# A change to a kernel

A Trainium2 kernel in raw Bass. Each change is traced through the code before it is run; then its result is given, and at the end why.

## The inputs

From the reference program:

~~~python
kernel_name = 'mk_vit_tower_cls_d2_tok_img1024_r4_af2195'
~~~

The reference program's inputs, by name, type and shape:

~~~text
x: float32 [32, 3, 96, 96]
cls_tok: float32 [1, 1, 256]
L0_tok_W: float32 [768, 256]
L0_tok_b: float32 [256]
L0_attn_Wq: float32 [256, 256]
L0_attn_bq: float32 [256]
L0_attn_Wk: float32 [256, 256]
L0_attn_bk: float32 [256]
L0_attn_Wv: float32 [256, 256]
L0_attn_bv: float32 [256]
L0_attn_dist_emb: float32 [511, 16]
L0_attn_Wo: float32 [256, 256]
L0_attn_bo: float32 [256]
L0_attn_ln_gamma: float32 [256]
L0_attn_ln_beta: float32 [256]
L0_ffn_ln1_g: float32 [256]
L0_ffn_ln1_b: float32 [256]
L0_ffn_ln2_g: float32 [256]
L0_ffn_ln2_b: float32 [256]
L0_ffn_Wq: float32 [256, 256]
L0_ffn_bq: float32 [256]
L0_ffn_Wk: float32 [256, 256]
L0_ffn_bk: float32 [256]
L0_ffn_Wv: float32 [256, 256]
L0_ffn_bv: float32 [256]
L0_ffn_Wo: float32 [256, 256]
L0_ffn_bo: float32 [256]
L0_ffn_Wr: float32 [256, 8]
L0_ffn_br: float32 [8]
L0_ffn_e_w1: float32 [8, 256, 1024]
L0_ffn_e_b1: float32 [8, 1024]
L0_ffn_e_w2: float32 [8, 1024, 256]
L0_ffn_e_b2: float32 [8, 256]
L1_attn_Wq: float32 [256, 256]
L1_attn_bq: float32 [256]
L1_attn_Wk: float32 [256, 256]
L1_attn_bk: float32 [256]
L1_attn_Wv: float32 [256, 256]
L1_attn_bv: float32 [256]
L1_attn_Wo: float32 [256, 256]
L1_attn_bo: float32 [256]
L1_attn_m: float32 [16]
L1_ffn_qw: float32 [256, 256]
L1_ffn_qb: float32 [256]
L1_ffn_kw: float32 [256, 64]
L1_ffn_kb: float32 [64]
L1_ffn_vw: float32 [256, 64]
L1_ffn_vb: float32 [64]
L1_ffn_ow: float32 [256, 256]
L1_ffn_ob: float32 [256]
L1_ffn_gate_w: float32 [256, 8]
L1_ffn_w1: float32 [8, 256, 512]
L1_ffn_w2: float32 [8, 512, 256]
L1_ffn_norm1_w: float32 [256]
L1_ffn_norm2_w: float32 [256]
~~~

## The kernel

This version passes the check below. Parts that the changes do not touch are left out, as marked.

~~~python
from contextlib import ExitStack
import numpy as np
import concourse.bass as bass
from concourse import mybir
F32 = mybir.dt.float32
I32, U32 = mybir.dt.int32, mybir.dt.uint32
ALU = mybir.AluOpType
ACT = mybir.ActivationFunctionType
AX = mybir.AxisListType
IMAGES, PER = 32, 3
GROUPS = -(-IMAGES // PER)
PATCH, SIDE = 16, 6
SEQ = SIDE * SIDE + 1
TOK = PER * SEQ
E, HEADS, HD = 256, 16, 16
CT = E // 128
# ... lines 17 to 39 left out
COLS = ["a_bq", "a_bk", "a_bv", "f_g1", "f_b1", "f_g2", "f_b2", "f_bq", "f_bk", "f_bv",
# ... lines 41 to 43 left out
def build_tower(nc, A):
    ctx = ExitStack()
    with ctx:
# ... lines 47 to 50 left out
        bank = [ctx.enter_context(nc.psum_tensor(f"bank{i}", [128, 512], F32)) for i in range(8)]
# ... lines 52 to 54 left out
        causal = sb("causal", [TOK, SEQ])
        of_image = sb("of_image", [TOK, PER])
        same_head = sb("same_head", [128, 128])
        before = sb("before", [TOK, TOK])
# ... lines 59 to 115 left out
        DVE_LINKS = {"rel": 10, "causal": 7, "gqa": 8}
        POOL_LINKS = {"rel": 2, "causal": 2, "gqa": 2}
        def attention(tag, banks, same_buffers=None):
# ... lines 119 to 124 left out
            for n, shape in dict(
                    xin=[TOK, E], h0=[TOK, E], res=[TOK, E], hold=[TOK, E], work=[TOK, E], work2=[TOK, E],
# ... lines 127 to 133 left out
            for n in ("x3", "xin", "xT_psum", "xT", "qk_psum", "v_psum", "qT", "kT", "qM", "kB", "vB", "s_psum",
                      "shifted", "exped", "probs", "pT_psum", "pT", "c_psum", "cx", "cT_psum", "cT", "o_psum",
                      "stat", "rstd", "stat2", "rstd2", "in2", "bias_in", "done", "dve", "pool"):
                if (tag, n) not in (("rel", "in2"), ("causal", "qT")):
                    L["s_" + n] = sem(f"{tag}_{n}")
            return L
        a1 = attention("rel", bank[0:4])
        a2 = attention("causal", bank[4:8])
# ... lines 142 to 157 left out
        ln.update(xin=a1["xin"], hold=a1["hold"], xT=a1["xT"], q=a1["vB"], qT=a1["qT"], cT=a1["cT"],
                           sq=a1["sc"][:, 0:2 * E].rearrange("p (i e) -> p i e", i=2),
                           km=kb_flat[0:TOK, 0:PER * E].rearrange("p (j e) -> p j e", j=PER),
                           kv=kb_flat[:, PER * E:2 * PER * E].rearrange("p (c j d) -> p c j d", c=CT, j=PER))
# ... lines 162 to 179 left out
        s_nT_psum = sem("s_nT_psum")
# ... lines 181 to 228 left out
        causal_loads = [(mats[:, A_MATS:F_MATS], A["mats"][:, A_MATS:F_MATS]), (causal[:], A["c_causal"]),
# ... lines 230 to 373 left out
            for lo, hi in SPANS:
                sp.wait_ge(s_fin, hi)
                sp.dma_start(A["out"][:, lo * E:hi * E], H[:, lo * E:hi * E]).then_inc(s_out, 16)
            sp.wait_ge(s_out, 16 * len(SPANS))
        @block.tensor
        def _(pe):
            def transpose_in(L, n):
                pe.wait_ge(L["s_xin"], L["at"] + n + 1)
                for c in range(CT):
                    last = nc.tensor.transpose(L["b"][0][:, c * TOK:(c + 1) * TOK], L["xin"][:, c * 128:(c + 1) * 128],
                                               ident[0:TOK, 0:TOK])
                last.then_inc(L["s_xT_psum"], 1)
            def project(L, n, p):
                pe.wait_ge(L["s_xT"], L["at"] + n + 1)
                for w, dst in (("q", L["b"][1]), ("k", L["b"][2])):
                    for m in range(CT):
                        for c in range(CT):
                            last = nc.tensor.matmul(dst[:, m * TOK:(m + 1) * TOK],
                                                    mat(f"{p}_W{w}", c, m * 128, (m + 1) * 128), L["xT"][:, c, :],
                                                    start=(c == 0), stop=(c == CT - 1))
                last.then_inc(L["s_qk_psum"], 1)
            def project_values(L, n, p):
                pe.wait_ge(L["s_x3"], L["at"] + n + 1)
                for j in range(PER):
                    dst = (L["b"][0][0:TOK, j * E:(j + 1) * E] if j < 2 else L["b"][3][0:TOK, 0:E])
                    for c in range(CT):
                        last = nc.tensor.matmul(dst, L["x3"][:, c, j, :], mat(f"{p}_Wv", c), start=(c == 0), stop=(c == CT - 1))
                last.then_inc(L["s_v_psum"], 1)
            def scores(L, n):
                pe.wait_ge(L["s_qM"], L["at"] + n + 1)
                for c in range(CT):
                    pe.wait_ge(L["s_kB"], CT * (L["at"] + n) + c + 1)
                    for b, (lo, hi) in enumerate(((0, K0), (K0, SEQ))):
                        dst = L["b"][1 + b][0:TOK, 0:(hi - lo) * HEADS].rearrange("p (k h) -> p k h", h=HEADS)
                        for j in range(PER):
                            last = nc.tensor.matmul(dst[:, :, c * HC:(c + 1) * HC], L["qM"][:, c, j, :],
                                                    L["kB"][:, c, j * SEQ + lo:j * SEQ + hi, :],
                                                    start=(j == 0 and c == 0), stop=(j == PER - 1 and c == CT - 1),
                                                    skip_group_check=True)
                last.then_inc(L["s_s_psum"], 1)
            def transpose_probs(L, n):
                pe.wait_ge(L["s_probs"], L["at"] + n + 1)
                for t in range(CHUNKS):
                    w = min(HPC * SEQ, HS - t * HPC * SEQ)
                    dst = L["b"][0 if t < 3 else 3][0:w, (t % 3) * TOK:(t % 3 + 1) * TOK]
                    last = nc.tensor.transpose(dst, L["pr"][:, t * HPC * SEQ:t * HPC * SEQ + w], ident[0:TOK, 0:TOK])
                last.then_inc(L["s_pT_psum"], 1)
            def contexts(L, n):
                pe.wait_ge(L["s_pT"], L["at"] + n + 1)
                for j in range(PER):
                    dst = L["b"][1][0:SEQ, j * E:(j + 1) * E] if j < 2 else L["b"][2][0:SEQ, 0:E]
                    for t in range(CHUNKS):
                        h = min(HPC, HEADS - t * HPC)
                        at = t * HPC * HD
                        last = nc.tensor.matmul(dst[:, at:at + h * HD],
                                                L["pT"][0:h * SEQ, t, j * SEQ:(j + 1) * SEQ],
                                                L["vB"][0:h * SEQ, j, at:at + h * HD],
                                                start=True, stop=True)
                last.then_inc(L["s_c_psum"], 1)
            def transpose_ctx(L, n):
                pe.wait_ge(L["s_cx"], L["at"] + n + 1)
                carry_pe(L["b"][0])
                for c in range(CT):
                    for j in range(PER):
                        at = c * TOK + j * SEQ
                        last = nc.tensor.transpose(L["b"][0][:, at:at + SEQ], L["cx"][:, j, c * 128:(c + 1) * 128],
                                                   ident[0:SEQ, 0:SEQ])
                last.then_inc(L["s_cT_psum"], 1)
            def output(L, n, p):
                pe.wait_ge(L["s_cT"], L["at"] + n + 1)
                for c in range(CT):
                    last = nc.tensor.matmul(L["b"][3][0:TOK, 0:E], L["cT"][:, c, :], mat(f"{p}_Wo", c),
                                            start=(c == 0), stop=(c == CT - 1))
                last.then_inc(L["s_o_psum"], 1)
            def embed(n, first=False):
                pe.wait_ge(s_patch, 16 * (n + 1))
                if not first:
                    pe.wait_ge(a1["s_vB"], n)
                for k in range(PK):
                    last = nc.tensor.matmul(tokens_psum, patches[:, k, :], wtok[:, k, :],
# ... lines 454 to 462 stand in the diff
                        if u >= 2:
                            pe.wait_ge(s_qe, 6 * n + u - 1)
                        dst = a1["b"][1 + u % 2][0:TOK, 0:(hi - lo) * HEADS]
                        dst = dst.rearrange("p (r h) -> p r h", h=HEADS)
                        for c in range(CT):
                            last = nc.tensor.matmul(dst[:, :, c * HC:(c + 1) * HC], x[:, c, :],
                                                    table[:, lo:hi, :], start=(c == 0), stop=(c == CT - 1),
                                                    skip_group_check=True)
                        last.then_inc(s_qe_psum, 1)
            def router_T(L, n, s_in, src, s_psum):
                pe.wait_ge(s_in, L["at"] + n + 1)
                for c in range(CT):
                    last = nc.tensor.transpose(L["b"][0][:, c * TOK:(c + 1) * TOK], src[:, c * 128:(c + 1) * 128],
                                               ident[0:TOK, 0:TOK])
                last.then_inc(s_psum, 1)
            def router(logits_psum, n, s_T, dstT, w, s_logit):
                pe.wait_ge(s_T, n + 1)
                for c in range(CT):
                    last = nc.tensor.matmul(logits_psum, dstT[:, c, :], w[:, c, :],
                                            start=(c == 0), stop=(c == CT - 1))
                last.then_inc(s_logit, 1)
            def rank(M, part):
                lo, hi = PARTS[part]
                pe.wait_ge(M["s_chosen"], part + 1)
                def flat(x):
                    return x[:, lo:hi, :].rearrange("p g e -> p (g e)")
                dst = bank[0][0:TOK, lo * EXPERTS:hi * EXPERTS]
                nc.tensor.matmul(dst, before[:, :], flat(tmp8[1]), start=True, stop=False)
                last = nc.tensor.matmul(dst, ones[:, :], flat(tmp8[2]), start=False, stop=True)
                if part:
                    dst = bank[0][0:TOK, hi * EXPERTS:(hi + 1) * EXPERTS]
                    nc.tensor.matmul(dst, ones[:, :], flat(tmp8[1]), start=True, stop=False)
                    last = nc.tensor.matmul(dst, ones[:, :], flat(tmp8[2]), start=False, stop=True)
                last.then_inc(M["s_rank_psum"], 1)
            def first_layer(n, causal=True, last=False):
                m = n - 1
# ... lines 499 to 507 stand in the diff
                pe.wait_ge(s_qe, 6 * n + 6)
                scores(a1, n)
                if not last:
                    embed(n + 1)
# ... lines 512 to 530 stand in the diff
            pe.wait_ge(s_wtok, 16)
            embed(0, first=True)
            pe.wait_ge(s_const, 16 * N_CONST)
            transpose_in(a1, 0)
            project(a1, 0, "a")
            first_layer(0, causal=False)
            pe.wait_ge(s_rest, 16 * N_REST)
            with pe.Fori(1, GROUPS - 1) as n:
                first_layer(n)
            first_layer(GROUPS - 1, last=True)
            m = GROUPS - 1
            transpose_in(a2, m)
            project(a2, m, "f")
            rank(m0, 0)
            project_values(a2, m, "f")
            scores(a2, m)
            transpose_probs(a2, m)
            contexts(a2, m)
            transpose_ctx(a2, m)
            output(a2, m, "f")
            router_T(a2, m, a2["s_in2"], a2["work2"], s_nT_psum)
            router(logits0_psum, m, s_nT, nT, wr0, s_log)
            def experts(M):
                nf, width = M["nf"], M["width"]
                pe.wait_ge(M["s_plan"], 1)
                def down(u, f, b):
                    pe.wait_ge(M["s_act"], RING + u * nf + f + 1)
                    return nc.tensor.matmul(bank[5][:, 0:E], mid[:, f, :], down_of(M, b)[:, f * E:(f + 1) * E],
                                            start=(f == 0), stop=(f == nf - 1))
                def tail(u, b):
                    down(u, nf - 2, b)
                    down(u, nf - 1, b).then_inc(M["s_down"], 1)
                def tile(i, b, e, t, parity, u):
                    pe.wait_ge(M["s_x_rows"], 16 * (u + 1))
                    carry_pe(bank[4])
                    pe.wait_ge(M["s_x_T"], u + 1)
                    carry_pe(bank[4])
                    for c in range(CT):
                        last = nc.tensor.transpose(bank[4][:, c * TILE:(c + 1) * TILE],
                                                   x_rows[b][parity][:, c * 128:(c + 1) * 128], ident[:, :])
                    last.then_inc(M["s_xT_psum"], 1)
                    after_first(pe, i, b, t, lambda: tail(u - 1, (b - 1) % BUFS if is_first(t) else b))
                    if is_first(t):
                        pe.wait_ge(s_weights[b], weights_there(M, i, b))
                    pe.wait_ge(M["s_x_T"], u + 2)
                    for f in range(nf):
                        pe.wait_ge(M["s_act"], RING + u * nf + f - 3)
                        for c in range(CT):
                            at = c * width + f * 128
                            last = nc.tensor.matmul(bank[f % RING][:, 0:TILE], up_of(M, b)[:, at:at + 128], x_T[:, c, :],
                                                    start=(c == 0), stop=(c == CT - 1))
                        last.then_inc(M["s_up"], 1)
                        if f == 2:
                            pe.wait_ge(M["s_y"], u + 1)
                        if f >= 2:
                            down(u, f - 2, b)
                pe.sem_inc(M["s_xT_psum"], 2)
                pe.sem_inc(M["s_down"], 1)
                walk(pe, M, tile)
                tail(tiles_so_far(pe, M) - 1, (EXPERTS - 1) % BUFS)
            rank(m0, 1)
            experts(m0)
            def cos_block_1(n, first=False):
                if not first:
                    pe.wait_ge(ln["s_done"], n)
                pe.wait_ge(ln["s_xin"], n + 1)
                for c in range(CT):
                    last = nc.tensor.transpose(ln["b"][0][:, c * TOK:(c + 1) * TOK], ln["xin"][:, c * 128:(c + 1) * 128],
                                               ident[0:TOK, 0:TOK])
                last.then_inc(ln["s_xT_psum"], 1)
            def cos_block_2(n):
                pe.wait_ge(ln["s_xT"], n + 1)
                for i, w in enumerate("qkv"):
                    for c in range(CT):
                        last = nc.tensor.matmul(ln["b"][1 + i][0:TOK, 0:E], ln["xT"][:, c, :], mat(f"l_W{w}", c),
                                                start=(c == 0), stop=(c == CT - 1))
                last.then_inc(ln["s_qkv_psum"], 1)
            def cos_block_3(n):
                pe.wait_ge(ln["s_qn"], n + 1)
                for c in range(CT):
# ... lines 611 to 620 left out
            def cos_block_4(n):
                pe.wait_ge(ln["s_qT"], n + 1)
# ... lines 623 to 635 left out
            def gqa_router_T(m):
                pe.wait_ge(a3["s_x3"], a3["at"] + m + 2)
                router_T(a3, m, a3["s_in2"], a3["work2"], s_gT_psum)
# ... lines 639 to 641 left out
            def second_layer(n, gqa=True, last=False):
# ... lines 643 to 653 left out
                if gqa:
                    transpose_ctx(a3, m)
                    output(a3, m, "g")
# ... lines 657 to 679 left out
            output(a3, n, "g")
            router_T(a3, n, a3["s_in2"], a3["work2"], s_gT_psum)
# ... lines 682 to 685 left out
        def _(act):
# ... lines 687 to 703 left out
                        src[:, c * TOK:(c + 1) * TOK].rearrange("p (j k) -> p j k", k=SEQ)[:, :, None, :]
                        .to_broadcast([128, PER, HPC, SEQ]), ACT.Identity,
                        bias=col(p + "_b1", c), scale=col(p + "_g1", c))
                last.then_inc(L["s_x3"], 1)
            def own_rows(L):
                blocks = L["qM"][:].rearrange("p c j (i k) -> p c (j i) k", k=SEQ)
                return blocks[:, :, 0:PER * PER:PER + 1, :]
            def queries_keys(L, n, bq, bk):
                act.wait_ge(L["s_qk_psum"], L["at"] + n + 1)
                if L is a1:
                    for c in range(CT):
                        last = nc.scalar.activation(L["qT"][:, c, :], L["b"][1][:, c * TOK:(c + 1) * TOK], ACT.Identity,
                                                    bias=col(bq, c))
                    last.then_inc(L["s_qT"], 1)
                for c in range(CT):
                    nc.scalar.activation(L["kT"][:, c, :], L["b"][2][:, c * TOK:(c + 1) * TOK], ACT.Identity,
                                         bias=col(bk, c)).then_inc(L["s_kT"], 1)
                if L is not a1:
                    for c in range(CT):
                        last = nc.scalar.activation(own_rows(L)[:, c],
                                                    L["b"][1][:, c * TOK:(c + 1) * TOK].rearrange("p (j k) -> p j k", k=SEQ),
                                                    ACT.Identity, bias=col(bq, c))
                    last.then_inc(L["s_qM"], 1)
            def spread_queries(L, n):
                act.wait_ge(L["s_qT"], n + 1)
                nc.scalar.activation(own_rows(L), L["qT"][:].rearrange("p c (j k) -> p c j k", k=SEQ), ACT.Copy)\
                    .then_inc(L["s_qM"], 1)
            def exps(L, n):
                act.wait_ge(L["s_shifted"], L["at"] + n + 1)
                nc.scalar.activation(L["pr"][:].rearrange("p (h k) -> p k h", h=HEADS),
                                     L["sc"][:].rearrange("p (k h) -> p k h", h=HEADS), ACT.Exp, scale=HD ** -0.5)\
                    .then_inc(L["s_exped"], 1)
            def probs_T(L, n):
                act.wait_ge(L["s_pT_psum"], L["at"] + n + 1)
                full = HPC * SEQ
                nc.scalar.activation(L["pT"][0:full, 0:3, :].rearrange("p t q -> p (t q)"), L["b"][0][0:full, 0:3 * TOK], ACT.Copy)
                nc.scalar.activation(L["pT"][0:full, 3:5, :].rearrange("p t q -> p (t q)"), L["b"][3][0:full, 0:2 * TOK], ACT.Copy)
                nc.scalar.activation(L["pT"][0:SEQ, 5, :], L["b"][3][0:SEQ, 2 * TOK:3 * TOK], ACT.Copy)\
                    .then_inc(L["s_pT"], 1)
            def ctx_out(L, n):
                act.wait_ge(L["s_c_psum"], L["at"] + n + 1)
                nc.scalar.activation(L["cx"][:, 0:2, :].rearrange("p j e -> p (j e)"), L["b"][1][0:SEQ, 0:2 * E], ACT.Copy)
                nc.scalar.activation(L["cx"][:, 2, :], L["b"][2][0:SEQ, 0:E], ACT.Copy).then_inc(L["s_cx"], 1)
            def ctx_T(L, n, bv):
                act.wait_ge(L["s_cT_psum"], L["at"] + n + 1)
                for c in range(CT):
                    last = nc.scalar.activation(L["cT"][:, c, :], L["b"][0][:, c * TOK:(c + 1) * TOK], ACT.Identity,
                                                bias=col(bv, c))
                last.then_inc(L["s_cT"], 1)
            def distances(n):
                for i in range(2):
                    for part in range(3):
                        u = 3 * i + part
                        lo, hi = REL_CUTS[part], REL_CUTS[part + 1]
                        act.wait_ge(s_qe_psum, 6 * n + u + 1)
                        nc.scalar.activation(qe[:, i, lo * HEADS:hi * HEADS],
                                             a1["b"][1 + u % 2][0:TOK, 0:(hi - lo) * HEADS], ACT.Copy)\
                            .then_inc(s_qe, 1)
            def normed_T(n, first=False):
                act.wait_ge(s_nT_psum, n + 1)
                for c in range(CT):
                    last = nc.scalar.activation(nT[:, c, :], a2["b"][0][:, c * TOK:(c + 1) * TOK], ACT.Identity,
                                                bias=col("f_b2", c), scale=col("f_g2", c))
                last.then_inc(s_nT, 1)
                act.wait_ge(a2["s_in2"], n + 1)
                act.dma_start(X_dram[bass.ds(n * TOK, TOK)], a2["work2"][:]).then_inc(s_rows, 16)
                act.wait_ge(a2["s_done"], n + 1)
                act.dma_start(SUM_dram[bass.ds(n * TOK, TOK)], of_group(H, n)).then_inc(s_rows, 16)
            act.dma_start(LIST_dram[0], A["c_list0"]).then_inc(s_init, 16)
            act.dma_start(LIST_dram[1], A["c_list1"]).then_inc(s_init, 16)
            def first_layer(n, causal=True, last=False):
                m = n - 1
                queries_keys(a1, n, "a_bq", "a_bk")
                distances(n)
                spread_queries(a1, n)
                if causal:
                    copy_scaled(a2, m, "f")
                    queries_keys(a2, m, "f_bq", "f_bk")
                    exps(a2, m)
                    probs_T(a2, m)
# ... lines 784 to 798 stand in the diff
            first_layer(0, causal=False)
            with act.Fori(1, GROUPS - 1) as n:
                first_layer(n)
            first_layer(GROUPS - 1, last=True)
            def gate_exps(part):
                lo, hi = PARTS[part]
                act.wait_ge(s_shifted0, part + 1)
                nc.scalar.activation(tmp8[1][:, lo:hi, :], tmp8[0][:, lo:hi, :], ACT.Exp).then_inc(m0["s_exp"], 1)
            m = GROUPS - 1
            gate_exps(0)
            copy_scaled(a2, m, "f")
            queries_keys(a2, m, "f_bq", "f_bk")
            exps(a2, m)
            probs_T(a2, m)
            ctx_out(a2, m)
            ctx_T(a2, m, "f_bv")
            normed_T(m)
            gate_exps(1)
            def gelus(M, norm, bias):
                nf = M["nf"]
                act.sem_inc(M["s_act"], RING)
                act.wait_ge(M["s_plan"], 1)
                def tile(i, b, e, t, parity, u):
                    if is_first(t) and bias:
                        act.wait_ge(s_weights[b], weights_there(M, i, b))
                    act.wait_ge(M["s_xT_psum"], u + 3)
                    for c in range(CT):
                        kw = dict(bias=col("f_b2", c), scale=col("f_g2", c)) if norm else {}
                        last = nc.scalar.activation(x_T[:, c, :], bank[4][:, c * TILE:(c + 1) * TILE],
                                                    ACT.Identity if norm else ACT.Copy, **kw)
                    last.then_inc(M["s_x_T"], 1)
                    for f in range(nf):
                        act.wait_ge(M["s_up"], u * nf + f + 1)
                        kw = dict(bias=b_up[b][:, f:f + 1]) if bias else {}
                        nc.scalar.activation(mid[:, f, :], bank[f % RING][:, 0:TILE], ACT.Gelu, **kw)\
                            .then_inc(M["s_act"], 1)
                        if f == 2 and is_first(t):
                            def load_next():
                                act.wait_ge(M["s_down"], u + 1)
                                act.wait_ge(M["s_y"], u + 1)
                                load_expert(act, M, nc.s_assert_within(e + 2, 2, EXPERTS - 1), (b + 2) % BUFS)
                            if b == BUFS - 1:
                                load_next()
                            else:
                                with act.If(i < EXPERTS // BUFS):
                                    load_next()
                act.sem_inc(M["s_x_T"], 1)
                walk(act, M, tile)
            gelus(m0, True, True)
            nc.scalar.activation(inv_scale[:, 0, :], cols[:, COLS.index("l_m"), :], ACT.Sigmoid)\
                .then_inc(s_scale, 1)
            act.wait_ge(s_scale, 1)
            nc.scalar.activation(inv_scale[:, 1, :], inv_scale[:, 0, :], ACT.Exp, scale=-float(np.log(SEQ)))\
                .then_inc(s_scale, 1)
            def cos_1(n):
                act.wait_ge(ln["s_xT_psum"], n + 1)
                nc.scalar.activation(ln["xT"][:].rearrange("p c t -> p (c t)"), ln["b"][0][:, 0:CT * TOK], ACT.Copy)\
                    .then_inc(ln["s_xT"], 1)
            def cos_2(n):
                act.wait_ge(ln["s_qkv"], n + 1)
                nc.scalar.activation(ln["sq"][:], ln["q"][:, 0:2, :], ACT.Square).then_inc(ln["s_squares"], 1)
            def cos_3(n):
                act.wait_ge(ln["s_qT_psum"], n + 1)
                nc.scalar.activation(ln["qT"][:].rearrange("p c t -> p (c t)"), ln["b"][0][:, 0:CT * TOK], ACT.Copy)\
                    .then_inc(ln["s_qT"], 1)
            def cos_4(n):
                act.wait_ge(ln["s_cT_psum"], n + 1)
                nc.scalar.activation(ln["cT"][:].rearrange("p c t -> p (c t)"), ln["b"][3][:, 0:CT * TOK], ACT.Copy)\
                    .then_inc(ln["s_cT"], 1)
            def src_T(n):
                act.wait_ge(s_gT_psum, n + 1)
                nc.scalar.activation(gT[:].rearrange("p c t -> p (c t)"), a3["b"][0][:, 0:CT * TOK], ACT.Copy)\
                    .then_inc(s_gT, 1)
                act.wait_ge(a3["s_in2"], a3["at"] + n + 1)
                act.dma_start(X_dram[bass.ds(n * TOK, TOK)], a3["work2"][:]).then_inc(s_rows, 16)
                act.dma_start(SUM_dram[bass.ds(n * TOK, TOK)], a3["work2"][:]).then_inc(s_rows, 16)
            def second_layer(n, gqa=True, last=False):
                m = n - 1
                if gqa:
                    queries_keys(a3, m, "g_qb", "g_kb")
# ... lines 879 to 883 left out
                if gqa:
                    ctx_out(a3, m)
                    ctx_T(a3, m, "g_vb")
# ... lines 887 to 909 left out
            ctx_out(a3, m)
            ctx_T(a3, m, "g_vb")
# ... lines 912 to 915 left out
        def _(dve):
# ... lines 917 to 946 left out
            def keys(L, n):
                for c in range(CT):
                    dve.wait_ge(L["s_kT"], CT * (L["at"] + n) + c + 1)
# ... lines 950 to 961 left out
            def shift(L, n, extra):
                dve.wait_ge(L["s_s_psum"], L["at"] + n + 1)
                for b, (lo, hi) in enumerate(((0, K0), (K0, SEQ))):
# ... lines 965 to 969 left out
                    elif extra == "causal":
                        ins = nc.vector.tensor_tensor(o, s, causal[:, lo:hi, None].to_broadcast(
# ... lines 972 to 987 left out
            def rel_post(n):
# ... lines 989 to 995 left out
                link(a1, n, normed(a1["work2"][:], a1["work"][:], a1["mv2"][:, 0:1], a1["rs2"][:, 0:1]))
                link(a1, n, nc.vector.tensor_tensor(a1["work2"][:], a1["work2"][:], row("a_g"), ALU.mult))
                nc.vector.tensor_tensor(of_group(H, n), a1["work2"][:], a1["hold"][:], ALU.add).then_inc(a1["s_done"], 1)
# ... lines 999 to 1018 left out
            def causal_norm(n, first=False):
# ... lines 1020 to 1026 left out
                normed(a2["work2"][:], a2["work"][:], a2["mv2"][:, 0:1], a2["rs2"][:, 0:1]).then_inc(a2["s_in2"], 1)
                end_links(a2)
            def gqa_post(n):
# ... lines 1030 to 1039 left out
                nc.vector.scalar_tensor_tensor(a3["work2"][:], a3["work"][:], a3["rs2"][:, 0:1], row("g_n1"),
                                               ALU.mult, ALU.mult).then_inc(a3["s_in2"], 1)
            dve.wait_ge(s_const, 16 * N_CONST)
            def first_layer(n, causal=True, last=False):
                m = n - 1
                if causal:
# ... lines 1046 to 1048 left out
                if causal:
                    keys(a2, m)
                    values(a2, m)
                    shift(a2, m, "causal")
# ... lines 1053 to 1060 left out
                if causal:
# ... lines 1062 to 1067 left out
                if causal:
# ... lines 1069 to 1071 left out
            first_layer(0, causal=False)
# ... lines 1073 to 1208 left out
            shift(a2, m, "causal")
# ... lines 1210 to 1362 left out
        def _(pool):
# ... lines 1364 to 1474 left out
            def first_layer(n, causal=True, last=False):
                m = n - 1
                if causal:
                    causal_rstd(m)
                rel_biases(n)
                if causal:
# ... lines 1481 to 1484 left out
                if causal:
                    causal_rstd2(m)
                rel_rstd2(n)
                if causal:
# ... lines 1489 to 1493 left out
            first_layer(0, causal=False)
# ... lines 1495 to 1594 left out
    last = emb.shape[0] // 2
# ... lines 1596 to 1643 left out
~~~

## The check

Each version is built for the chip and then run in the instruction-level simulator with its race detector on. The run must end, and the outputs must be finite and agree with the reference within bounds. A version can fail by a data race, a semaphore race, a deadlock, NaN or inf, wrong values, a read of memory that it has not written, or a refusal by the build. The simulator fills memory that was never written with NaN and refuses most reads of bytes that still belong to an earlier tile.

## Change 1, to the kernel above

~~~diff
--- before.py
+++ after.py
@@ -454,9 +454,11 @@
                                             start=(k == 0), stop=(k == PK - 1))
                 last.then_inc(s_tok, 1)
             def distances(n):
-                pe.wait_ge(a1["s_qT"], n + 1)
-                pe.wait_ge(a1["s_kT"], CT * (n + 1))
                 for i, (x, table) in enumerate(((a1["qT"], relq), (a1["kT"], relk))):
+                    if i == 0:
+                        pe.wait_ge(a1["s_qT"], n + 1)
+                    else:
+                        pe.wait_ge(a1["s_kT"], CT * (n + 1))
                     for part in range(3):
                         u = 3 * i + part
                         lo, hi = REL_CUTS[part], REL_CUTS[part + 1]
@@ -499,9 +501,9 @@
                 distances(n)
                 if causal:
                     pe.wait_ge(a1["s_done"], n)
+                    transpose_in(a2, m)
                 project_values(a1, n, "a")
                 if causal:
-                    transpose_in(a2, m)
                     project(a2, m, "f")
                     project_values(a2, m, "f")
                     scores(a2, m)
@@ -512,19 +514,17 @@
                 if causal:
                     transpose_probs(a2, m)
                     contexts(a2, m)
+                    transpose_ctx(a2, m)
                 transpose_probs(a1, n)
                 if causal:
-                    transpose_ctx(a2, m)
+                    output(a2, m, "f")
                 contexts(a1, n)
                 if causal:
-                    output(a2, m, "f")
+                    router_T(a2, m, a2["s_in2"], a2["work2"], s_nT_psum)
                 transpose_ctx(a1, n)
                 output(a1, n, "a")
                 if not last:
                     transpose_in(a1, n + 1)
-                if causal:
-                    router_T(a2, m, a2["s_in2"], a2["work2"], s_nT_psum)
-                if not last:
                     project(a1, n + 1, "a")
                 if causal:
                     router(logits0_psum, m, s_nT, nT, wr0, s_log)
@@ -784,15 +784,14 @@
                 exps(a1, n)
                 if causal:
                     ctx_out(a2, m)
+                    ctx_T(a2, m, "f_bv")
                 probs_T(a1, n)
+                ctx_out(a1, n)
                 if causal:
-                    ctx_T(a2, m, "f_bv")
-                ctx_out(a1, n)
+                    normed_T(m)
                 ctx_T(a1, n, "a_bv")
                 if not last:
                     copy_scaled(a1, n + 1)
-                if causal:
-                    normed_T(m)
             act.wait_ge(s_const, 16 * N_CONST)
             act.wait_ge(s_zeroed, 1)
             copy_scaled(a1, 0)
~~~

### Trace

1. Hunks, in order.
 - `distances` (PE): the wait on `a1["s_kT"]` moves from before both tables to the start of `i == 1`. Touches `qT`, `kT`, a1's `b[1]` and `b[2]` (banks 1 and 2), `s_qT`, `s_kT`, `s_qe`.
 - PE `first_layer`: `transpose_in(a2, m)` moves ahead of `project_values(a1, n)`. Touches bank 4 and banks 0 and 3.
 - PE, later part: `transpose_ctx(a2)`, `output(a2)` and `router_T(a2)` each move earlier. Touches banks 4 and 7, `s_cx`, `s_cT`, `s_in2`, `s_nT_psum`.
 - ACT `first_layer`: `ctx_T(a2)` goes before `probs_T(a1)`, and `normed_T(m)` before `ctx_T(a1)`.

2. `distances`, PE side. TOK is 3*37 = 111. With n = 0, `i == 0` waits only for `s_qT` >= 1. The units are u = 0, 1, 2, with `dst = a1["b"][1 + u % 2][0:TOK, ...]`, so the banks are 1, 2, 1. The line `if u >= 2: pe.wait_ge(s_qe, 6 * n + u - 1)` adds nothing for u = 0 or u = 1. The question is who still uses banks 1 and 2 at that point.

3. Who fills them: `project(a1, 0, "a")` has `("q", L["b"][1]), ("k", L["b"][2])`, so bank 1 holds q and bank 2 holds k, each in columns 0 to 221. Who reads them: ACT's `queries_keys`. For a1 it first writes `qT` from `L["b"][1]` and does `last.then_inc(L["s_qT"], 1)`; only then come two activations that read `L["b"][2][:, c * TOK:(c + 1) * TOK]` into `kT`, each incrementing `s_kT`.

4. Unit u = 0 writes bank 1. Both bank 1 reads end before `s_qT` reaches 1, since ACT is a strict FIFO and the increment sits on the second one. That write is covered.

5. Unit u = 1 writes bank 2 with `start=(c == 0)`. Does any wait place it after the two `kT` activations? Its PE predecessors waited for `s_qT` >= 1, and for `s_xT` and earlier values in `project`. `s_qT` is raised before either `kT` activation runs. The old line `pe.wait_ge(a1["s_kT"], CT * (n + 1))`, here 2, stood before u = 0 and closed exactly this; it now executes only at u = 3. Nothing closes the gap.

6. Do the footprints meet? The write covers partitions 0 to 110, from column 0 for `(hi - lo) * HEADS` columns. The reads cover all 128 partitions, columns 0 to 221. `REL_CUTS` is left out, but any nonempty part covers columns 0 to 15, which the c = 0 read uses. Even with disjoint columns, the Trainium skill's PSUM page makes a TensorE write and a ScalarE read on one bank and quadrant at once a collision, with no arbitration.

7. A middle trip, n = 5: `s_qT` >= 6 is met after the q activations of trip 5, while `s_kT` is at least 10 from trip 4 and 12 is needed. Unit u = 1 has no wait on 12. The last trip, n = 10, is the same with 11, 20 and 22. The later wait at `i == 1` does protect the `kT` operand of u = 3 to 5, so only the bank 2 overwrite is exposed.

8. The moved `transpose_in(a2, m)`: it writes bank 4. The earlier reader is `normed_T(m - 1)`, and PE's `router` waited for `s_nT` before ending the previous trip. Its new neighbour writes banks 0 and 3. No conflict there. Its `s_xin` comes from lines left out.

9. Cross-engine order: PE runs `contexts(a2)`, `transpose_ctx(a2)`, `transpose_probs(a1)`, `output(a2)`, `contexts(a1)`, `router_T`, `transpose_ctx(a1)`. ACT runs `ctx_out(a2)`, `ctx_T(a2)`, `probs_T(a1)`, `ctx_out(a1)`, `normed_T`, `ctx_T(a1)`. Each ACT wait names a PE step issued earlier, and the reverse, so these two queues make no cycle.

10. `router_T` now needs `s_in2` before `output(a1, n)`. If DVE ran `rel_post(n)` ahead of `causal_norm(m)`, that would be a cycle. Those call lines are left out. Pool prints `causal_rstd2(m)` before `rel_rstd2(n)`, which speaks for causal first. Bank 4 is safe for `router_T`: `output(a2)` waited for `s_cT`, after ACT's `ctx_T` reads.

11. Forecast: the race of step 5 is met in the first group, before any causal step, and holds on every schedule because no semaphore orders the pair. A hang in the left-out DVE order ranks below it. The race detector should report PE's bank 2 write against ACT's `kT` reads.

Verdict before the run: it fails with a data race (chance of passing: 4 in 100).

### Result

The version failed with a data race.

~~~text
PsumBankConflict: PSUM bank conflict (core 0): PE WRITE(bank2) and the earlier Activation READ(bank2) both use PSUM bank 2, partitions 0-31, and nothing orders them: the earlier instruction is Activation instruction #8 and engine PE is only synchronized with Activation instructions through #6.
Prior Instruction I-3569 : ACT Activation out=[dt.float32@sb_rel_kT_set+111:[[222, 128], [1, 111]]] in=[dt.float32@bank2_set+111:[[512, 128], [1, 111]], dt.float32@sb_cols_set+3:[[28, 128], [1, 1]], 1, 0] func=ActivationFunctionType.Identity  update:S[rel_kT]++1
Current Instruction I-237 :  PE Matmult out=[dt.float32@bank2_set:[[512, 111], [16, 24], [1, 8]]] in=[dt.float32@sb_relq_set+200:[[584, 128], [1, 192]], dt.float32@sb_rel_qT_set:[[222, 128], [1, 111]]] start_tensor_calc=True stop_tensor_calc=False tile_size=(128, 128) tile_position=(0, 0) 
~~~

## Trying a fix

Step 5 found it: Activation #8 is the c = 1 read of bank 2 into kT at +111, PE is synchronized only through #6, the second qT activation, and I-237 is unit u = 1. The repair needs s_kT before that unit; u = 0 may keep its early start.

~~~diff
--- before.py
+++ after.py
@@ -458,8 +458,8 @@
                     if i == 0:
                         pe.wait_ge(a1["s_qT"], n + 1)
-                    else:
-                        pe.wait_ge(a1["s_kT"], CT * (n + 1))
                     for part in range(3):
                         u = 3 * i + part
+                        if u == 1:
+                            pe.wait_ge(a1["s_kT"], CT * (n + 1))
                         lo, hi = REL_CUTS[part], REL_CUTS[part + 1]
                         if u >= 2:
~~~

The wait for CT * (n + 1) now precedes the first write to bank 2, and being earlier in PE's queue it also covers the kT operand of u = 3 to 5. ACT raises s_kT before its own distances, so it adds no cycle. The remaining risk is hidden: the moved router_T, and normed_T's wait on a2's s_done, depend on a left-out DVE order that likely serves causal work first. Passing is more likely than not. Chance of passing: 77 in 100.

The patched version passed the check.

The run confirms that waiting for `s_kT` at `u == 1` removes the race, and it ends with the moved calls in place, which says nothing of a chip, where the patched version was not run. The patch cures the fault. It gives up only the overlap of u = 1 with the key copies; u = 0 keeps its early start. The forecast guessed at the left-out DVE order. No hunk was tested alone.

## Why change 1 failed

The deciding rule comes from the message and the Trainium skill's PSUM page: a TensorE write and a ScalarE read of one bank and quadrant must be ordered. Before the change both waits stood ahead of the loop, and the one for `s_kT` protected the bank as well as the operand. A chip would be exposed too (not run): overlapping accesses raise an error and spoil the reads, and the write replaces key columns not yet copied.

The trace in hindsight. Step 5 decided it: it placed the `s_kT` wait at u = 3 and found nothing between `s_qT` and the bank 2 write of u = 1. The recount agrees with steps 2 and 7: TOK is 111, GROUPS is 11, and the last trip needs 11 on `s_qT` and 22 on `s_kT`.

Steps 6, 8 and 10 touched left-out lines: `REL_CUTS`, the `s_xin` increment and the DVE order; step 10 weighed that order by Pool's printed calls. Step 9 says too much where it lets each ACT wait name a PE step, and the reverse: `normed_T` also waits for a2's `s_in2`, which DVE raises in `causal_norm`, and for a2's `s_done`, whose increment is left out, and PE's `router_T` waits for that same `s_in2`. Its finding that the direct waits between the two queues make no cycle stands. The hang doubted in step 10 is settled for the simulator, because the patched version keeps the moved `router_T` and `normed_T` and ends.

To carry over. When a wait is moved later toward the operand it seems to guard, check whether it also kept an earlier write off a PSUM bank that the signalling engine is still using; here the `s_kT` wait protected both `kT` and bank 2.
